# A change to a kernel

A Trainium2 kernel in raw Bass. Each change is traced through the code before it is run; then its result is given, and at the end why.

## The inputs

From the reference program:

~~~python
kernel_name = 'mk_adaln_d2_jaxref_r8_f9ac0c'
~~~

The reference program's inputs, by name, type and shape:

~~~text
L0_attn_J: float32 [4, 1024, 128]
L0_attn_W_Q: float32 [128, 128]
L0_attn_W_K: float32 [128, 128]
L0_attn_gamma: float32 [128]
L0_attn_beta: float32 [128]
L0_ffn_gate_w: float32 [8, 128]
L0_ffn_gate_b: float32 [8]
L0_ffn_w1: float32 [8, 128, 512]
L0_ffn_b1: float32 [8, 512]
L0_ffn_w2: float32 [8, 512, 128]
L0_ffn_b2: float32 [8, 128]
L0_c: float32 [4, 128]
L0_wmod: float32 [128, 768]
L1_attn_W_emb: float32 [2048, 128]
L1_attn_W_anchor: float32 [64, 64]
L1_attn_W_out: float32 [128, 1024]
L1_attn_b_out: float32 [128]
L1_ffn_w1_w: float32 [512, 128]
L1_ffn_w1_s: float32 [512]
L1_ffn_w2_w: float32 [512, 128]
L1_ffn_w2_s: float32 [512]
L1_ffn_h1_w: float32 [512, 512]
L1_ffn_h1_s: float32 [512]
L1_ffn_h2_w: float32 [512, 512]
L1_ffn_h2_s: float32 [512]
L1_ffn_w3_w: float32 [128, 512]
L1_ffn_w3_s: float32 [128]
L1_c: float32 [4, 128]
L1_wmod: float32 [128, 768]
~~~

## The kernel

This version passes the check below. Parts that the changes do not touch are left out, as marked.

~~~python
import itertools
from contextlib import ExitStack
import concourse.bass as bass
from concourse import mybir
ALU = mybir.AluOpType
ACT = mybir.ActivationFunctionType
F32 = mybir.dt.float32
F32R = mybir.dt.float32r
I32 = mybir.dt.int32
U32 = mybir.dt.uint32
X = mybir.AxisListType.X
B, N, D = 4, 1024, 128
T = N // 128
# ... lines 14 to 26 left out
NROW = 5
R_GG, R_GBETA, R_GB0, R_C1A1, R_SA1 = range(NROW)
# ... lines 29 to 33 left out
    def __init__(self, sem, jobs, by=1):
        self.sem, self.jobs, self.by = sem, list(jobs), by
# ... lines 36 to 49 left out
        self.sem, self.jobs = sem, list(jobs)
        self.at = {job: i for i, job in enumerate(self.jobs)}
        self.raised = 0
    def done(self, job):
        return self.sem, self.at[job] + 1
# ... lines 55 to 58 left out
def build(nc, ins, out):
    ctx = ExitStack()
    with ctx:
        def sb(name, shape, dt=F32):
            return ctx.enter_context(nc.sbuf_tensor(name, shape, dt))
        def sem(name):
            return ctx.enter_context(nc.semaphore(name))
        def f(ap):
            return ap.bitcast(F32)
        xa = sb("xa", [128, B, T, 128])
# ... lines 69 to 75 left out
        rows = sb("rows", [128, B, NROW, 128])
# ... lines 77 to 109 left out
        LNS = ("L0a", "L0i", "L0b", "L1a", "L1b")
# ... lines 111 to 113 left out
        nmr = {k: sb(f"nmr_{k}", [128, B, T]) for k in ("L0a", "L0b")}
# ... lines 115 to 150 left out
        w_oa = at("w_oa", 94, [128, H, 128])
        a_raw = at("a_raw", 0, [128, H * A])
        oh_f = at("oh_f", 48, [32, 1024])
        tri_f = at("tri_f", 52, [128, 128])
        ones_f = at("ones_f", 53, [128, 128])
        zeros = at("zeros", 54, [128, GT, 128])
        z = at("z", 56, [128, 2, T, 128])
        h0T = at("h0T", 64, [128, 2, G, GW])
        h0 = at("h0", 72, [128, T, 128])
        pm = at("pm", 76, [128, 2, 128])
        pcat = at("pcat", 77, [128, 2, 128])
        zb = at("zb", 80, [128, 2, T, 128])
        h1T = at("h1T", 88, [128, 2, G, GW])
        h1 = at("h1", 96, [128, 2, T, 128])
        wm = at("wm", 80, [128, 2, 768])
        mod = at("mod", 88, [128, 2, 6, 128])
        all_rows = at("all_rows", 96, [128, NROW, 128])
        work = at("work", 99, [128, 4, 128])
        gb_rows = at("gb_rows", 101, [128, 2, 128])
        wkq = at("wkq", 102, [128, 2, 128])
        first_rows = at("first_rows", 103, [128, 2, 128])
        wbuf = at("wbuf", 56, [128, 3, 2, 2, 512], F32R)
        xs = at("xs", 80, [128, 3, GT, 128])
        ysb = at("ysb", 86, [128, 2, GT, 128])
        yT = at("yT", 90, [128, 2, GW])
        ended = at("ended", 72, [128, NT, E])
        ended_at = at("ended_at", 79, [128, NT, E])
        mpick = at("mpick", 73, [128, NT, HC, E])
        mcnt = at("mcnt", 76, [128, E])
        mten = at("mten", 77, [128, 8, NT])
        mcmp = at("mcmp", 78, [128, E, E])
        moved = at("moved", 64, [128, B * TOP_K * T, E])
        movedf = at("movedf", 67, [128, B * TOP_K * T])
        hn = at("hn", 56, [128, T, 128])
        misc = at("misc", 60, [128, 2, GW])
        tmp = at("tmp", 64, [128, 2, GW])
        cmat = at("cmat", 68, [128, AC, 128])
        xb = at("xb", 72, [128, 2, T, 128])
        yb = at("yb", 80, [128, TOP_K, T, 128])
        ps = ctx.enter_context(nc.psum_tensor("ps", [128, 8, 512], F32))
        scratch = nc.dram_tensor("rows_by_batch", (B, NROW * 128), F32, kind="Internal").ap()
        wsplit = nc.dram_tensor("w_split", (E, 128, 2048), F32, kind="Internal").ap()
        disp = nc.dram_tensor("rows_by_expert", (DUMMY + GW, 128), F32, kind="Internal").ap()
        ydisp = nc.dram_tensor("y_by_expert", (NT * GW, 128), F32, kind="Internal").ap()
        gs2, ts, cs, bs, tiles_ = range(G), range(T), range(HC), range(B), range(NT)
        bgs = [(b, g) for b in bs for g in gs2]
        l_mod, l_mod1, l_ln, l_small, l_rows, l_rows1, l_scr, l_ffn, l_emb, l_dummy, l_pad = (sem(n) for n in
            ("mod_loaded", "mod1_loaded", "gamma_beta_loaded", "small_loaded", "rows_loaded", "rows1_loaded", "rows_written",
             "ffn_loaded", "emb_loaded", "dummy_written", "pads_written"))
        l_x = [sem(f"x_loaded{b}") for b in bs]
        l_w = [sem(f"w_loaded{q}") for q in range(4)]
        w_stored = [sem(f"w_stored{q}") for q in range(4)]
        scattered = [sem(f"scattered{b}") for b in bs]
        u_pool, u_silu = sem("consts_made"), sem("silu_made")
# ... lines 205 to 210 stand in the diff
        pe_zT, pe_h0 = Once(sem("pe_zT"), bgs), Once(sem("pe_h0"), bgs)
        pe_gram, pe_P = Once(sem("pe_gram"), bs), Once(sem("pe_P"), bs)
        pe_raw, pe_jn = Once(sem("pe_raw"), bgs), Once(sem("pe_jn"), bgs)
        pe_zbT, pe_h1 = Once(sem("pe_zbT"), bgs), Once(sem("pe_h1"), bgs)
        pe_gate, pe_rank, pe_cnt = Once(sem("pe_gate"), bs), Once(sem("pe_rank"), bs), sem("pe_cnt")
        act_z, act_zb = Once(sem("act_z"), bgs[1:]), Once(sem("act_zb"), bgs[1:])
        dve_z = Once(sem("dve_z"), ["z", "zb"])
        act_h0T, act_h0 = Once(sem("act_h0T"), bgs), Once(sem("act_h0"), bgs)
        act_h1T, act_h1 = Once(sem("act_h1T"), bgs), Once(sem("act_h1"), bgs)
        act_gs, act_th = Once(sem("act_gs"), bs), Once(sem("act_th"), bs)
        dve_var = {k: Once(sem(f"dve_var_{k}"), bs) for k in ("L0a", "L0i", "L0b")}
        dve_nmr = {k: Once(sem(f"dve_nmr_{k}"), bs) for k in ("L0a", "L0b")}
        POOL_ROOTS = {"L0a": 3, "L0i": 2, "L0b": 1}
        pool_rs = {k: Once(sem(f"pool_rs_{k}"), range(n)) for k, n in POOL_ROOTS.items()}
        dve_pm, dve_pcat = Once(sem("dve_pm"), bs), Once(sem("dve_pcat"), bs)
        dve_x1 = Once(sem("dve_x1"), bgs)
        dve_gt, dve_gap, dve_sel, dve_w = (Once(sem(n), bs) for n in ("dve_gt", "dve_gap", "dve_sel", "dve_w"))
        dve_rank, dve_pos = Once(sem("dve_rank"), bs), Once(sem("dve_pos"), bs)
        dve_tot, dve_meta, dve_ypos = Once(sem("dve_tot"), bs), sem("dve_meta"), sem("dve_ypos")
        jcs = [(j, c) for j in tiles_ for c in cs]
        m_w = [sem(f"m_w{s}") for s in range(3)]
        m_x = [sem(f"m_x{s}") for s in range(3)]
        y_stored = [sem(f"y_stored{s}") for s in range(2)]
        mp_x, mp_f, mp_s, mp_y = (Once(sem(n), o) for n, o in
                                  (("mp_x", tiles_), ("mp_f", jcs), ("mp_s", tiles_), ("mp_y", tiles_)))
        ma_hi, ma_gelu, ma_y = (Once(sem(n), o) for n, o in (("ma_hi", tiles_), ("ma_gelu", jcs), ("ma_y", tiles_)))
        md_lo, md_split, md_y = (Once(sem(n), o) for n, o in (("md_lo", tiles_), ("md_split", jcs), ("md_y", tiles_)))
        def loaded(sems, j):
            return sems[j % len(sems)], 16 * (j // len(sems) + 1)
        out_stored = [[sem(f"out_stored{i}{g}") for g in gs2] for i in range(2)]
        gathered = [sem(f"gathered{g}") for g in gs2]
        pe_res = Events(sem("pe_res"), [("A", 0), ("h3T", 0), ("A", 1), ("h3T", 1), ("F", 0), ("F", 1)])
        pe_h2T = Events(sem("pe_h2T"), gs2)
        pe_logits = Events(sem("pe_logits"), ts)
        pe_maxT = Events(sem("pe_maxT"), ts)
        pe_shift = Events(sem("pe_shift"), ts)
        pe_z = Events(sem("pe_z"), ts)
        pe_attnT = Events(sem("pe_attnT"), [(t, h) for t in ts for h in range(2)])
        pe_fin = Events(sem("pe_fin"), ["s"] + [("C", j) for j in range(4)] + [("O", g) for g in gs2])
        def ffn_jobs(g, part):
            if part == "ab":
                return [(g, k, c) for c in cs for k in "ab"]
            return [(g, part)] if part == "y" else [(g, part, c) for c in cs]
        ffn_order = [(0, "ab"), (0, "h1"), (1, "ab"), (0, "h2"), (1, "h1"), (0, "y"), (1, "h2"), (1, "y")]
        pe_ffn = Events(sem("pe_ffn"), [j for o in ffn_order for j in ffn_jobs(*o)])
        act_hi = Events(sem("act_hi"), [(g, c) for g in gs2 for c in cs])
        act_y0 = Events(sem("act_y0"), gs2)
        act_hT = Events(sem("act_hT"), gs2)
        act_maxT = Events(sem("act_maxT"), ts)
        act_exp = Events(sem("act_exp"), ts)
        act_attnT = Events(sem("act_attnT"), [(t, h) for t in ts for h in range(2)])
        act_zs = Events(sem("act_zs"), ["z"])
        act_y = Events(sem("act_y"), [("A", 0), ("A", 1), ("F", 0), ("F", 1)])
        act_h3T = Events(sem("act_h3T"), gs2)
# ... lines 265 to 298 left out
        def z_done(b, g):
            return act_z.done((b, g)) if b or g else dve_z.done("z")
# ... lines 301 to 310 left out
        def over_tiles(row, b, n):
            return rows[:, b, row, :].unsqueeze(1).broadcast_to([128, n, 128])
# ... lines 313 to 316 left out
        def _(sp):
# ... lines 318 to 323 left out
            load(xa[:, 0], by_tile(ins["x"][0]), l_x[0])
            load(wm[:, 1, :], ins["wmod"][:, 768:1536], l_mod1)
            load(gb_rows[0:B, 0, :], ins["gamma"].partition_broadcast(B), l_ln)
            load(gb_rows[0:B, 1, :], ins["beta"].partition_broadcast(B), l_ln)
# ... lines 328 to 331 left out
            for b in range(1, B):
                load(xa[:, b], by_tile(ins["x"][b]), l_x[b])
# ... lines 334 to 337 left out
            for i, s in enumerate((l_rows, l_rows1)):
# ... lines 339 to 404 left out
        @block.gpsimd
        def _(pool):
            gp = nc.gpsimd
            gp.memset(ident[:, :], 0.0).then_inc(u_pool, 1)
            gp.memset(ones[:, :], 1.0).then_inc(u_pool, 1)
            gp.memset(ones_f[:, :], 1.0).then_inc(u_pool, 1)
            gp.memset(neghalf[:, :], -0.5).then_inc(u_pool, 1)
            gp.memset(oh_f[:, :], 0.0).then_inc(u_pool, 1)
            pool.wait_ge(u_pool, 5)
            gp.affine_select(out=ident[:, :], in_=ident[:, :], compare_op=ALU.not_equal, fill=1.0, base=0,
                             pattern=[[-1, 128]], channel_multiplier=1).then_inc(u_pool, 1)
            gp.affine_select(out=tri_f[:, :], in_=ones_f[:, :], compare_op=ALU.is_gt, fill=0.0, base=0,
                             pattern=[[1, 128]], channel_multiplier=-1).then_inc(u_pool, 1)
            for base in (0, -H):
                v = oh_f[:, :].rearrange("p (h a) -> p h a", h=H)
                gp.affine_select(out=v, in_=v, compare_op=ALU.not_equal, fill=1.0, base=base,
                                 pattern=[[-1, H], [0, A]], channel_multiplier=1).then_inc(u_pool, 1)
                pool.wait_ge(u_pool, 8 if base == 0 else 9)
            gp.memset(zeros[:, :, :], 0.0).then_inc(u_pool, 1)
            def rstd(k, b):
                pool.wait_ge(*dve_var[k].done(b))
                gp.tensor_tensor(rs[k][:, b, :], ve[k][:, :], neghalf[:, :], ALU.pow)\
                    .then_inc(*pool_rs[k].raise_(b))
            def scatter(b, part):
                pool.wait_ge(*act_h1.done((b, 1)))
                pool.wait_ge(*dve_pos.done(b))
                for t in part:
                    for k in range(TOP_K):
                        gp.indirect_dma_start(disp, bass.IndirectOffsetOnAxis(pos[:, b, k, t:t + 1].bitcast(U32), 0),
                                              h1[:, b % 2, t, :], None).then_inc(scattered[b], 16)
            done = [0]
            def settled(ins_):
                done[0] += 1
                ins_.then_inc(pool_mod, 1)
                pool.wait_ge(pool_mod, done[0])
            def modulation(l):
                pool.wait_ge(*act_raw.done(l))
                mj = mod[0:B, l].rearrange("p (a j) d -> p j a d", a=2)
                w_ = work[0:B]
                settled(gp.tensor_scalar(mj[:, 1], mj[:, 1], 1.0, None, ALU.add))
                settled(gp.tensor_scalar(w_[:, 0:2, :], mj[:, 2], 0.0, 2.0, ALU.is_ge, ALU.mult))
                settled(gp.tensor_scalar(w_[:, 0:2, :], w_[:, 0:2, :], -1.0, None, ALU.add))
                settled(gp.tensor_tensor(w_[:, 2:4, :], w_[:, 0:2, :], mj[:, 2], ALU.mult))
                settled(gp.tensor_scalar(w_[:, 2:4, :], w_[:, 2:4, :], 0.25, None, ALU.max))
                settled(gp.tensor_tensor(mj[:, 2], w_[:, 0:2, :], w_[:, 2:4, :], ALU.mult))
            r_ = all_rows[0:B]
            rstd("L0a", 0)
            modulation(0)
            pool.wait_ge(l_ln, 32)
            settled(gp.tensor_tensor(r_[:, R_GG, :], mod[0:B, 0, 2, :], gb_rows[0:B, 0, :], ALU.mult))
            gp.tensor_tensor(r_[:, R_GBETA, :], mod[0:B, 0, 2, :], gb_rows[0:B, 1, :], ALU.mult)\
                .then_inc(*pool_rows.raise_(0))
            rstd("L0a", 1)
            modulation(1)
# ... lines 459 to 466 stand in the diff
                for t, k in places:
                    g = t // GT
                    if b and (t, k) == (g * GT, 0):
                        pool.wait_ge(*dve_comb.now(g, b - 1))
                    gp.indirect_dma_start(yb[:, k, t, :], None, ydisp,
                                          bass.IndirectOffsetOnAxis(ypos[:, b, k, t:t + 1].bitcast(U32), 0))\
                        .then_inc(gathered[g], 16)
            def rstd1(k, g, b):
                pool.wait_ge(*var[k].now(g, b))
                gp.tensor_tensor(rs[k][:, 0, g * GT:(g + 1) * GT], ve[k][:, g * GT:(g + 1) * GT], neghalf[:, 0:GT],
                                 ALU.pow).then_inc(*root[k].raise_(g))
            def modulate(g, b):
                pool.wait_ge(*norm["L1a"].now(g, b))
                h = hn[:, g * GT:(g + 1) * GT, :]
                gp.tensor_tensor(h, h, over_tiles(R_C1A1, b, GT), ALU.mult).then_inc(*pool_mul.raise_(g))
                pool.wait_ge(*pool_mul.now(g, b))
                gp.tensor_tensor(h, h, over_tiles(R_SA1, b, GT), ALU.add).then_inc(*pool_h.raise_(g))
            pool.wait_ge(dve_ypos, 1)
            pool.wait_ge(y_stored[0], 16 * ((NT + 1) // 2))
            pool.wait_ge(y_stored[1], 16 * (NT // 2))
            places = [(t, k) for t in ts for k in range(TOP_K)]
            gather(0, places)
            for g in gs2:
                rstd1("L1a", g, 0)
                modulate(g, 0)
            for b in bs:
                more = b + 1 < B
                pool.wait_ge(*dve_rec.now(0, b))
                asum = misc[:, :, :].rearrange("p a n -> p (a n)")
                gp.tensor_tensor(misc[:, :, :].rearrange("p k (h a) -> p (k h) a", a=A),
                                 ring[:, 0:2, :].rearrange("p k (h a) -> p (k h) a", a=A),
                                 lrec[:, :].unsqueeze(2).broadcast_to([128, H, A]), ALU.mult)\
                    .then_inc(*pool_attn0.raise_(0))
                if more:
                    gather(b + 1, places[0:2])
                for t in range(1, T):
                    pool.wait_ge(*dve_attn.now(t, b))
                    if t == 1:
                        pool.wait_ge(*pe_attnT.now((0, 1), b))
                    else:
                        pool.wait_ge(*pool_asum.now(t - 1, b))
                    gp.tensor_tensor(asum, asum, ring[:, 2 * (t % 2):2 * (t % 2) + 2, :]
                                     .rearrange("p a n -> p (a n)"), ALU.add).then_inc(*pool_asum.raise_(t))
                    if more and t < T - 2:
                        gather(b + 1, places[2 * t:2 * t + 2])
                if more:
                    gather(b + 1, places[2 * (T - 2):])
                if more:
                    for g in gs2:
                        rstd1("L1a", g, b + 1)
                for g in gs2:
                    rstd1("L1b", g, b)
                if more:
                    pool.wait_ge(*dve_split.now((1, "ab", HC - 1), b))
# ... lines 521 to 523 left out
        def _(act):
# ... lines 525 to 546 left out
            def z_made(b):
                if b >= 2:
                    act.wait_ge(*pe_zT.done((b - 2, 1)))
                normalize("L0a", xa[:, b], z[:, b % 2], b, act_z)
            def zb_made(b):
                if b >= 2:
                    act.wait_ge(*pe_zbT.done((b - 2, 1)))
                normalize("L0b", xa[:, b], zb[:, b % 2], b, act_zb)
# ... lines 555 to 566 left out
                if b:
                    act.wait_ge(*pe_P.done(b - 1))
                copy(gs[:, :], ps[:, 1, 0:128]).then_inc(*act_gs.raise_(b))
            def h1T_out(b, g):
                act.wait_ge(*pe_zbT.done((b, g)))
                if b >= 2:
                    act.wait_ge(*pe_gate.done(b - 2))
                    act.wait_ge(*pe_h1.done((b - 2, 1)))
                from_psum(7, h1T[:, b % 2, g, :], act_h1T, (b, g), ACT.Identity, scale=col(C1B0, b), bias=col(SB0, b))
            def h1_out(b, g):
                act.wait_ge(*pe_h1.done((b, g)))
                if b == 0:
                    act.wait_ge(l_scr, 2 * 16)
                if b >= 2:
                    act.wait_ge(scattered[b - 2], TOP_K * T * 16)
                from_psum(7, h1[:, b % 2, g * GT:(g + 1) * GT, :].rearrange("p t d -> p (t d)"), act_h1, (b, g))
            def tanh(b):
                act.wait_ge(*dve_gap.done(b))
                if b:
                    act.wait_ge(*dve_w.done(b - 1))
                sc.activation(th[:, :], gap[:, :], ACT.Tanh, scale=0.5).then_inc(*act_th.raise_(b))
            def raw_out(l):
                act.wait_ge(*pe_setup.done(f"raw{l}"))
                for j in range(2):
                    last = copy(mod[0:B, l, 3 * j:3 * j + 3, :].rearrange("p j d -> p (j d)"), ps[0:B, 2 + 2 * l + j, 0:384])
                last.then_inc(*act_raw.raise_(l))
            act.wait_ge(l_mod, 32)
            sc.activation(silu[:, :], silu[:, :], ACT.Silu).then_inc(u_silu, 1)
            act.wait_ge(u_pool, 5)
            load_table(ACT.Tanh)
            def first_half(b):
                for g in gs2:
                    h0T_out(b, g)
                for g in gs2:
                    h0_out(b, g)
                gram_out(b)
            raw_out(0)
            z_made(0)
            raw_out(1)
            act.wait_ge(*dve_setup.done("modt0"))
            first_half(0)
            z_made(1)
            first_half(1)
            act.wait_ge(*dve_setup.done("modt"))
            for b in bs:
                zb_made(b)
                for g in gs2:
                    h1T_out(b, g)
                if 0 < b < B - 2:
                    z_made(b + 2)
                for g in gs2:
                    h1_out(b, g)
                tanh(b)
                if b == 0:
# ... lines 621 to 627 stand in the diff
                copy(w[:, 0, :], ffn_raw[:, at_:at_ + n]).then_inc(*f_hi.raise_(i))
            def x_hi(j):
                act.wait_ge(*mp_x.done(j))
                if j >= 2:
                    act.wait_ge(*mp_f.done((j - 2, HC - 1)))
                from_psum(0, hT[:, j % 2, 0, :], ma_hi, j)
            def gelu(j, c):
                act.wait_ge(*mp_f.done((j, c)))
                if j:
                    act.wait_ge(*md_split.done((j - 1, c)))
                bias = b1sel[:, j, c:c + 1]
                if c in ACT_HI:
                    if j >= 2:
                        act.wait_ge(*mp_s.done(j - 2))
                    sc.activation(ring[:, c, :], ps[:, 2 + c, :], ACT.Gelu, bias=bias)
                    from_psum(2 + c, hid[:, j % 2, c, 0, :], ma_gelu, (j, c), ACT.Gelu, bias=bias)
                else:
                    from_psum(2 + c, ring[:, c, :], ma_gelu, (j, c), ACT.Gelu, bias=bias)
            def y_out(j):
                act.wait_ge(*mp_s.done(j))
                if j >= 2:
                    act.wait_ge(*mp_y.done(j - 2))
                from_psum(6 + j % 2, yT[:, j % 2, :], ma_y, j, ACT.Identity, bias=b2sel[:, j:j + 1], scale=1.0)
            load_table(ACT.Gelu)
            act.wait_ge(f_lo, 4)
            act.wait_ge(dve_meta, 1)
            x_hi(0)
            for j in range(NT + 2):
                if j >= 2:
                    y_out(j - 2)
                for c in cs:
                    if j < NT:
                        gelu(j, c)
                    if c == 2 and j + 1 < NT:
                        x_hi(j + 1)
            def gates_scaled(b, g):
                act.wait_ge(gathered[g], 16 * TOP_K * GT * (b + 1))
                for t in range(g * GT, (g + 1) * GT):
                    last = sc.activation(yb[:, 0, t, :], yb[:, 0, t, :], ACT.Copy, scale=wgt[:, b, 0, t:t + 1])
                last.then_inc(*act_y0.raise_(g))
            def hT_attn(b, g):
                act.wait_ge(*pe_h2T.now(g, b))
                act.wait_ge(*pe_logits.before(T - 1, b))
                from_psum(g, hTa[:, 0, g, :], act_hT, g)
            def attnT_out(t, b):
                if t == 0:
                    act.wait_ge(*pe_ffn.before((1, "y"), b))
                for h in range(2):
                    act.wait_ge(*pe_attnT.now((t, h), b))
                    copy(attnT[:, 4 * h:4 * h + 4, t * 128:(t + 1) * 128],
                         ps[:, h, :].rearrange("p (k n) -> p k n", k=4)).then_inc(*act_attnT.raise_((t, h)))
            def hidden(g, part, b, midway=None):
                dst = hset(sets[g, part])
                def rounded_product(c):
# ... lines 682 to 788 left out
                    load_table(ACT.Exp)
                    maxT_out(0, b + 1)
                out_y(1, b)
        @block.vector
        def _(dve):
            v = nc.vector
            flat = "p a n -> p (a n)"
            first, second = [sem("dve_chain_a"), 0], [sem("dve_chain_b"), 0]
            chains = {"setup": first, "rows": first, "experts": first, **{b: second for b in bs}}
            def settle(own, ins_):
                chain = chains[own]
                chain[1] += 1
                ins_.then_inc(chain[0], 1)
                dve.wait_ge(chain[0], chain[1])
            def settle_alone(own, ins_):
                settle(own, ins_)
                v.memset(pad[:, :], 0.0)
            def norm_stats(own, k, at_, srcs):
                n = len(srcs)
                for i, s in enumerate(srcs):
                    last = v.bn_stats(stats[:, i, :], s)
                settle_alone(own, last)
                for i in range(n):
                    last = v.bn_aggr(mv[k][:, at_ + i, :], stats[:, i, :])
                settle(own, last)
                return v.tensor_scalar(ve[k][:, at_:at_ + n], mv[k][:, at_:at_ + n, 1], EPS, None, ALU.add)
            def split(own, dst_hi, dst_lo, src, ev, job):
                settle(own, v.tensor_copy(dst_hi, src))
                v.tensor_tensor(dst_lo, src, f(dst_hi), ALU.subtract).then_inc(*ev.raise_(job))
            def over_e(ap):
                return ap.unsqueeze(2).broadcast_to([128, T, E])
            def over_t(ap):
                return ap.unsqueeze(1).broadcast_to([128, T, E])
            def over_j(ap, n=E):
                return ap.unsqueeze(1).broadcast_to([128, NT, n])
            def inverse_root(k, b):
                own, y, v_ = "rows", rs[k][:, b, :], ve[k][:, :]
                dve.wait_ge(*dve_var[k].done(b))
                settle(own, v.tensor_scalar(y.bitcast(I32), v_.bitcast(I32), -0.5, ROOT_BITS, ALU.mult, ALU.add))
                for _ in range(3):
                    settle(own, v.tensor_tensor(newton[:, 0, :], y, v_, ALU.mult))
                    settle(own, v.scalar_tensor_tensor(newton[:, 1, :], newton[:, 0, :], -0.5, y, ALU.mult, ALU.mult))
                    settle(own, v.scalar_tensor_tensor(y, newton[:, 1, :], 1.5, y, ALU.add, ALU.mult))
            def norm_ready(k, b):
                if b >= POOL_ROOTS[k]:
                    inverse_root(k, b)
                minus_mean(k, b)
            def half_normalized(k, dst, job):
                for t in range(GT):
                    last = v.tensor_scalar(dst[:, 0, t, :], xa[:, 0, t, :], mv[k][:, t, 0:1], rs[k][:, 0, t:t + 1],
                                           ALU.subtract, ALU.mult)
                last.then_inc(*dve_z.raise_(job))
            def beta(b):
                dve.wait_ge(*act_z.done((b, 1)))
# ... lines 843 to 850 stand in the diff
                norm_stats("rows", "L0a", 0, [xa[:, b, t, :] for t in ts]).then_inc(*dve_var["L0a"].raise_(b))
            def minus_mean(k, b):
                if b < POOL_ROOTS[k]:
                    dve.wait_ge(*pool_rs[k].done(b))
                v.scalar_tensor_tensor(nmr[k][:, b, :], mv[k][:, :, 0], -1.0, rs[k][:, b, :], ALU.mult, ALU.mult)\
                    .then_inc(*dve_nmr[k].raise_(b))
            def centred(b):
                own = "rows"
                dve.wait_ge(*pe_P.done(b))
                if b >= 2:
                    dve.wait_ge(*pe_jn.done((b - 2, 1)))
                v.scalar_tensor_tensor(pm[:, b % 2, :], ps[:, 1, 128:256], D ** -0.5, ident[:, :], ALU.mult, ALU.add)\
                    .then_inc(*dve_pm.raise_(b))
# ... lines 864 to 869 stand in the diff
            def jn(t, bank):
                return ps[:, bank + t // GT, (t % GT) * 128:(t % GT + 1) * 128]
            def inner_stats(b):
                for g in gs2:
# ... lines 874 to 879 stand in the diff
                    dve.wait_ge(*pe_jn.done((b, g)))
                    for t in range(g * GT, (g + 1) * GT):
                        last = v.scalar_tensor_tensor(xa[:, b, t, :], jn(t, 4), rs["L0i"][:, b, t:t + 1], xa[:, b, t, :],
                                                      ALU.mult, ALU.add)
                    last.then_inc(*dve_x1.raise_((b, g)))
                dve.wait_ge(*dve_x1.done((b, 1)))
            def second_stats(b):
                v.memset(pad[:, :], 0.0)
                norm_stats("rows", "L0b", 0, [xa[:, b, t, :] for t in ts]).then_inc(*dve_var["L0b"].raise_(b))
            def choose(b):
                own = "rows"
                dve.wait_ge(*pe_gate.done(b))
                v.tensor_tensor(gt[:, :, :], ps[:, 6, GATES].rearrange("p (t e) -> p t e", t=T), over_t(gateb[:, :]),
                                ALU.add).then_inc(*dve_gt.raise_(b))
                dve.wait_ge(*dve_gt.done(b))
                settle(own, v.tensor_reduce(best[:, 0, :], gt[:, :, :], X, ALU.max))
                for k, src in enumerate((gt, g2)):
                    settle(own, v.tensor_tensor(eq[:, :, :], src[:, :, :], over_e(best[:, 2 * k, :]), ALU.is_equal))
                    settle(own, v.tensor_tensor(eq[:, :, :], eq[:, :, :], over_t(order[:, :]), ALU.mult))
                    settle(own, v.tensor_reduce(best[:, 2 * k + 1, :], eq[:, :, :], X, ALU.max))
                    settle(own, v.tensor_tensor(chosen[:, b, k], eq[:, :, :], over_e(best[:, 2 * k + 1, :]), ALU.is_equal))
                    if k == 0:
                        settle(own, v.scalar_tensor_tensor(g2[:, :, :], chosen[:, b, 0], TAKEN, gt[:, :, :], ALU.mult, ALU.add))
                        settle(own, v.tensor_reduce(best[:, 2, :], g2[:, :, :], X, ALU.max))
                        if b:
                            dve.wait_ge(*act_th.done(b - 1))
                        v.tensor_tensor(gap[:, :], best[:, 0, :], best[:, 2, :], ALU.subtract).then_inc(*dve_gap.raise_(b))
                v.tensor_tensor(sel[:, :, :], chosen[:, b, 0], chosen[:, b, 1], ALU.add).then_inc(*dve_sel.raise_(b))
                dve.wait_ge(*dve_sel.done(b))
            def totals(b):
                settle("rows", v.tensor_reduce(tsum[:, :], f(sel[:, :, :]).rearrange("p t e -> p e t"), X, ALU.add))
                dve.wait_ge(*pe_rank.done(b))
                v.tensor_tensor(tot[:, :], f(tot[:, :]), tsum[:, :], ALU.add).then_inc(*dve_tot.raise_(b))
            def weights(b):
                dve.wait_ge(*act_th.done(b))
                v.tensor_scalar(wgt[:, b, 0, :], th[:, :], 0.5, 0.5, ALU.mult, ALU.add)
                v.tensor_scalar(wgt[:, b, 1, :], th[:, :], -0.5, 0.5, ALU.mult, ALU.add).then_inc(*dve_w.raise_(b))
            def positions(b):
                own = "rows"
                dve.wait_ge(*pe_rank.done(b))
                v.tensor_tensor(rank[:, :, :], ps[:, 6, RANKS].rearrange("p (t e) -> p t e", t=T), over_t(erow[:, :]),
                                ALU.add).then_inc(*dve_rank.raise_(b))
                dve.wait_ge(*dve_rank.done(b))
                settle(own, v.tensor_tensor(place[:, :, :, :], chosen[:, b],
                                            rank[:, :, :].unsqueeze(1).broadcast_to([128, TOP_K, T, E]), ALU.mult))
                settle(own, v.tensor_reduce(posf[:, b], place[:, :, :, :], X, ALU.add))
                v.tensor_copy(pos[:, b], posf[:, b]).then_inc(*dve_pos.raise_(b))
            def plan_tiles():
                own = "rows"
                dve.wait_ge(pe_cnt, 1)
                settle(own, v.tensor_copy(mcnt[:, :], ps[:, 6, COUNTS]))
                v.tensor_tensor(padrow[:, :], mcnt[:, :], erow[:, :], ALU.add)
                settle(own, v.tensor_tensor(mcmp[:, :, :], mcnt[:, :].unsqueeze(2).broadcast_to([128, E, E]),
                                            thr[:, :].unsqueeze(1).broadcast_to([128, E, E]), ALU.is_gt))
                settle(own, v.tensor_reduce(mten[:, 0, 0:E], mcmp[:, :, :], X, ALU.add))
                settle(own, v.tensor_tensor(mcmp[:, :, :], mten[:, 0, 0:E].unsqueeze(1).broadcast_to([128, E, E]),
                                            upto[:, :, :], ALU.mult))
                settle(own, v.tensor_reduce(mten[:, 1, 0:E], mcmp[:, :, :], X, ALU.add))
# ... lines 938 to 940 left out
                v.tensor_reduce(mten[:, 2, :], ended[:, :, :], X, ALU.add)
# ... lines 942 to 945 left out
                settle(own, v.scalar_tensor_tensor(mten[:, 6, :], mten[:, 5, :], float(GW), mten[:, 4, :],
                                                   ALU.mult, ALU.add))
# ... lines 948 to 955 left out
                                            .broadcast_to([128, NT, HC, E]), ALU.mult))
                v.tensor_reduce(b1sel[:, :, :], mpick[:, :, :, :], X, ALU.add)
                settle(own, v.tensor_tensor(ended_at[:, :, :], ended[:, :, :], over_j(b2[:, :]), ALU.mult))
                v.tensor_reduce(b2sel[:, :], ended_at[:, :, :], X, ALU.add).then_inc(dve_meta, 1)
            def y_positions():
                own = "rows"
                first_tile, n = mten[:, 1, 0:E], B * TOP_K * T
                settle(own, v.tensor_tensor(mcnt[:, :], first_tile, mten[:, 0, 0:E], ALU.subtract))
                settle(own, v.scalar_tensor_tensor(mcnt[:, :], mcnt[:, :], float(GW), erow[:, :], ALU.mult, ALU.subtract))
                settle(own, v.tensor_tensor(moved[:, :, :], chosen[:, :, :, :, :].rearrange("p b k t e -> p (b k t) e"),
                                            mcnt[:, :].unsqueeze(1).broadcast_to([128, n, E]), ALU.mult))
                settle(own, v.tensor_reduce(movedf[:, :], moved[:, :, :], X, ALU.add))
                settle(own, v.tensor_tensor(movedf[:, :], movedf[:, :], posf[:, :, :, :].rearrange("p b k t -> p (b k t)"),
                                            ALU.add))
                v.tensor_copy(ypos[:, :, :, :].rearrange("p b k t -> p (b k t)"), movedf[:, :]).then_inc(dve_ypos, 1)
            def remainders(q, i):
                dve.wait_ge(*w_hi.done(q))
                v.tensor_tensor(parts[q % 2][:, :, i, 1, :], raw[q % 2][:, i], f(parts[q % 2][:, :, i, 0, :]),
                                ALU.subtract).then_inc(w_lo[q], 1)
            first_stats(0)
            dve.wait_ge(*pe_setup.done("cols0"))
            pt = ps[:, 1, 0:2 * B].rearrange("p (j b) -> p b j", b=B)
            v.tensor_scalar(modt[:, :, C1A0], pt[:, :, 0], 1.0, None, ALU.add)
            v.tensor_copy(modt[:, :, SA0], pt[:, :, 1]).then_inc(*dve_setup.raise_("modt0"))
            norm_ready("L0a", 0)
            half_normalized("L0a", z, "z")
            dve.wait_ge(*pe_setup.done("ww"))
            v.tensor_copy(wwt[:, :], ps[:, 6, 0:128]).then_inc(*dve_setup.raise_("wwt"))
            dve.wait_ge(u_pool, 9)
            v.tensor_copy(ltri[:, :], tri_f[:, :])
            v.tensor_copy(ones_r[:, :], ones_f[:, :]).then_inc(*dve_setup.raise_("consts"))
            first_stats(1)
            dve.wait_ge(*pe_setup.done("rows"))
            v.tensor_copy(first_rows[:, :, :].rearrange("p r d -> p (r d)"), ps[:, 6, 0:256])\
                .then_inc(*dve_setup.raise_("rows"))
            dve.wait_ge(*dve_setup.done("rows"))
            centred(0)
            norm_ready("L0a", 1)
            beta(0)
            inner_stats(0)
            dve.wait_ge(l_small, 8 * 16)
            dve.wait_ge(*pe_setup.done("cols"))
            pt = ps[:, 6, 0:6 * B].rearrange("p (j b) -> p b j", b=B)
            v.tensor_copy(modt[:, :, C1B0:GA1 + 1], pt[:, :, 0:3])
            v.tensor_scalar(modt[:, :, GABO], pt[:, :, 2], bout[:, :], None, ALU.mult)
            v.tensor_copy(modt[:, :, C1B1:SB1 + 1], pt[:, :, 3:5])
            v.tensor_scalar(modt[:, :, GBS3], pt[:, :, 5], fs[:, 4 * HC:4 * HC + 1], None, ALU.mult).then_inc(*dve_setup.raise_("modt"))
            settle("setup", v.tensor_copy(jv[:, :], ps[:, 6, 128:160]))
            residual_1(0)
            second_stats(0)
            v.tensor_scalar(order[:, :], jv[:, 0:E], -1.0, float(E), ALU.mult, ALU.add)
            v.tensor_scalar(erow[:, :], jv[:, 0:E], float(REGION), None, ALU.mult)
            v.tensor_scalar(thr[:, :], jv[:, 0:E], float(GW), None, ALU.mult)
            v.tensor_scalar(tot[:, :], jv[:, 0:E], 0.0, None, ALU.mult)
# ... lines 1010 to 1022 stand in the diff
            for b in bs:
                if b:
                    totals(b - 1)
                    weights(b - 1)
                if b == 1:
# ... lines 1028 to 1035 stand in the diff
                    inner_stats(b + 1)
                    inverse_root("L0i", b + 1)
                    residual_1(b + 1)
                choose(b)
# ... lines 1040 to 1053 stand in the diff
                w, at_, n = L1_PARTS[i]
                dve.wait_ge(*f_hi.done(i))
                v.tensor_tensor(w[:, 1, :], ffn_raw[:, at_:at_ + n], f(w[:, 0, :]), ALU.subtract).then_inc(f_lo, 1)
            def x_lo(j):
                dve.wait_ge(*ma_hi.done(j))
                v.tensor_tensor(hT[:, j % 2, 1, :], ps[:, 0, :], f(hT[:, j % 2, 0, :]), ALU.subtract)\
                    .then_inc(*md_lo.raise_(j))
            def split_expert(j, c):
                dve.wait_ge(*ma_gelu.done((j, c)))
                if j >= 2 and c == 0:
                    dve.wait_ge(*mp_s.done(j - 2))
                hi, lo = hid[:, j % 2, c, 0, :], hid[:, j % 2, c, 1, :]
                if c in ACT_HI:
                    v.tensor_tensor(lo, ring[:, c, :], f(hi), ALU.subtract).then_inc(*md_split.raise_((j, c)))
                else:
                    split("experts", hi, lo, ring[:, c, :], md_split, (j, c))
            def y_rows(j):
                dve.wait_ge(*mp_y.done(j))
                if j >= 2:
                    dve.wait_ge(*loaded(y_stored, j - 2))
                v.tensor_copy(ysb[:, j % 2].rearrange("p t d -> p (t d)"), ps[:, 1, :]).then_inc(*md_y.raise_(j))
            x_lo(0)
            for j in range(NT + 2):
                for c in cs:
                    if j < NT:
                        split_expert(j, c)
                    if c == 2 and j + 1 < NT:
                        x_lo(j + 1)
                    if c == 2 and j >= 2:
                        y_rows(j - 2)
            def combine(b, g):
                own, t_ = b, slice(g * GT, (g + 1) * GT)
                dve.wait_ge(*act_y0.now(g, b))
                for t in range(g * GT, (g + 1) * GT):
                    last = v.scalar_tensor_tensor(yb[:, 0, t, :], yb[:, 1, t, :], wgt[:, b, 1, t:t + 1], yb[:, 0, t, :],
                                                  ALU.mult, ALU.add)
                settle(own, last)
                settle(own, v.tensor_tensor(yb[:, 0, t_, :], yb[:, 0, t_, :], over_tiles(R_GB0, b, GT), ALU.mult))
                if b >= 2:
                    dve.wait_ge(out_stored[b % 2][g], 16 * (b // 2))
                v.tensor_tensor(xb[:, b % 2, t_, :], yb[:, 0, t_, :], xa[:, b, t_, :], ALU.add)\
                    .then_inc(*dve_comb.raise_(g))
                dve.wait_ge(*dve_comb.now(g, b))
                stats_of("L1a", g, b)
            def stats_of(k, g, b):
                v.memset(pad[:, :], 0.0)
                norm_stats(b, k, g * GT, [xb[:, b % 2, t, :] for t in range(g * GT, (g + 1) * GT)])\
                    .then_inc(*var[k].raise_(g))
            def normalized(k, g, b):
                dve.wait_ge(*root[k].now(g, b))
                for i in range(GT):
                    t = g * GT + i
                    dst = hn[:, t, :] if k == "L1a" else misc[:, g, i * 128:(i + 1) * 128]
                    last = v.tensor_scalar(dst, xb[:, b % 2, t, :], mv[k][:, t, 0:1], rs[k][:, 0, t:t + 1],
                                           ALU.subtract, ALU.mult)
                last.then_inc(*norm[k].raise_(g))
            def residual(p, g, bank, b):
                x_ = xb[:, b % 2, g * GT:(g + 1) * GT, :]
                dve.wait_ge(*pe_res.now((p, g), b))
                v.tensor_tensor(x_, x_, ps[:, bank, :].rearrange("p (t d) -> p t d", t=GT), ALU.add)\
# ... lines 1114 to 1140 left out
            def sums(t, b):
# ... lines 1142 to 1144 left out
                settle(b, v.tensor_reduce(lsum[:, :], exponentials(t), X, ALU.add))
# ... lines 1146 to 1151 left out
            def hidden(g, part, b, midway=None):
# ... lines 1153 to 1162 left out
                for c in cs:
                    dve.wait_ge(*act_ffn.now((g, part, c), b))
                    if part == "ab":
# ... lines 1166 to 1168 left out
                        elif g:
# ... lines 1170 to 1193 left out
            settle("rows", v.tensor_reduce(flag[:, :], ps[0:1, 0, 0:128], X, ALU.max))
            settle("rows", v.tensor_scalar(flag[:, :], flag[:, :], 0.0, None, ALU.is_gt))
# ... lines 1196 to 1264 left out
        def _(pe):
# ... lines 1266 to 1280 left out
            def z_transposed(b, g):
# ... lines 1282 to 1284 left out
                elif b:
# ... lines 1286 to 1315 left out
            def jn_raw(b):
                pe.wait_ge(*dve_pm.done(b))
                if b:
                    pe.wait_ge(*dve_var["L0i"].done(b - 1))
# ... lines 1320 to 1660 left out
def kernel(**inputs):
# ... lines 1662 to 1673 left out
    arrays = {
        "x": c(i["L0_attn_J"]),
        "W_Q": c(i["L0_attn_W_Q"]), "W_K": c(i["L0_attn_W_K"]),
        "gamma": c(i["L0_attn_gamma"]), "beta": c(i["L0_attn_beta"]),
# ... lines 1678 to 1699 left out
~~~

## The check

Each version is built for the chip and then run in the instruction-level simulator with its race detector on. The run must end, and the outputs must be finite and agree with the reference within bounds. A version can fail by a data race, a semaphore race, a deadlock, NaN or inf, wrong values, a read of memory that it has not written, or a refusal by the build. The simulator fills memory that was never written with NaN and refuses most reads of bytes that still belong to an earlier tile.

## Change 1, to the kernel above

~~~diff
--- before.py
+++ after.py
@@ -205,6 +205,7 @@
         pe_setup = Once(sem("pe_setup"), ["cols0", "raw0", "raw1", "ww", "rows", "cols"])
         dve_setup = Once(sem("dve_setup"), ["modt0", "wwt", "consts", "rows", "modt", "jv"])
         act_raw, pool_rows, pool_mod = Once(sem("act_raw"), range(2)), Once(sem("pool_rows"), range(2)), sem("pool_mod")
+        pool_beta = sem("pool_beta")
         w_hi, w_lo = Once(sem("w_hi"), range(4)), [sem(f"w_lo{q}") for q in range(4)]
         f_hi, f_lo = Once(sem("f_hi"), range(4)), sem("f_lo")
         u_emb, u_anch, u_anch_hi, u_vout = (sem(n) for n in ("emb_made", "anch_made", "anch_hi", "vout_made"))
@@ -459,8 +460,13 @@
             settled(gp.tensor_copy(r_[:, R_GB0, :], mod[0:B, 0, 5, :]))
             settled(gp.tensor_copy(r_[:, R_C1A1, :], mod[0:B, 1, 1, :]))
             gp.tensor_copy(r_[:, R_SA1, :], mod[0:B, 1, 0, :]).then_inc(*pool_rows.raise_(1))
-            for k, b in (("L0i", 0), ("L0b", 0), ("L0i", 1), ("L0a", 2)):
-                rstd(k, b)
+            rstd("L0i", 0)
+            rstd("L0b", 0)
+            pool.wait_ge(l_rows, 16)
+            pool.wait_ge(*act_z.done((1, 1)))
+            gp.tensor_tensor(xa[:, 1], xa[:, 1], over_tiles(R_GBETA, 1, T), ALU.add).then_inc(pool_beta, 1)
+            rstd("L0a", 2)
+            rstd("L0i", 1)
             for b in bs:
                 scatter(b, ts)
             def gather(b, places):
@@ -621,7 +627,7 @@
                     z_made(b + 2)
                 if b + 2 < B:
                     first_half(b + 2)
-                for q in ((0,), (1,), (2, 3), ())[b]:
+                for q in ((0,), (1,), (2,), (3,))[b]:
                     expert_hi(q)
             act.wait_ge(l_ffn, 16)
             for i, (w, at_, n) in enumerate(L1_PARTS):
@@ -843,8 +849,6 @@
                 if b == 0:
                     dve.wait_ge(*dve_z.done("z"))
                 row = over_tiles(R_GBETA, b, T) if b else first_rows[:, 1, :].unsqueeze(1).broadcast_to([128, T, 128])
-                if b == 1:
-                    dve.wait_ge(l_rows, 16)
                 settle("rows", v.tensor_tensor(xa[:, b], xa[:, b], row, ALU.add))
             def first_stats(b):
                 dve.wait_ge(l_x[b], 16)
@@ -864,6 +868,8 @@
                 dve.wait_ge(*dve_pm.done(b))
                 settle(own, v.tensor_reduce(pmean[:, :], pm[:, b % 2, :], X, ALU.add))
                 settle(own, v.tensor_scalar(pmean[:, :], pmean[:, :], -1.0 / D, None, ALU.mult))
+                if b == 1:
+                    dve.wait_ge(l_rows, 16)
                 v.scalar_tensor_tensor(pcat[:, b % 2, :], pm[:, b % 2, :], pmean[:, :],
                                        rows[:, b, R_GG, :] if b else first_rows[:, 0, :], ALU.add, ALU.mult)\
                     .then_inc(*dve_pcat.raise_(b))
@@ -874,6 +880,8 @@
                     dve.wait_ge(*pe_raw.done((b, g)))
                 norm_stats("rows", "L0i", 0, [jn(t, 2) for t in ts]).then_inc(*dve_var["L0i"].raise_(b))
             def residual_1(b):
+                if b == 1:
+                    dve.wait_ge(pool_beta, 1)
                 if b < POOL_ROOTS["L0i"]:
                     dve.wait_ge(*pool_rs["L0i"].done(b))
                 for g in gs2:
@@ -1010,13 +1018,12 @@
             v.tensor_tensor(upto[:, :, :], jv[:, 0:E].unsqueeze(1).broadcast_to([128, E, E]),
                             jv[:, 0:E].unsqueeze(2).broadcast_to([128, E, E]), ALU.is_le).then_inc(*dve_setup.raise_("jv"))
             dve.wait_ge(*dve_setup.done("jv"))
-            beta(1)
             norm_ready("L0b", 0)
             half_normalized("L0b", zb, "zb")
             centred(1)
-            inner_stats(1)
             v.tensor_copy(onehot[:, :], oh_f[:, :])
             first_stats(2)
+            inner_stats(1)
             def both(q):
                 for i in range(2):
                     remainders(q, i)
@@ -1028,8 +1035,8 @@
                     first_stats(3)
                     norm_ready("L0a", 3)
                 if b == B - 1:
+                    both(1)
                     both(2)
-                    both(3)
                 if b and b + 1 < B:
                     centred(b + 1)
                     beta(b + 1)
@@ -1040,14 +1047,15 @@
                 if b == 0:
                     norm_ready("L0a", 2)
                     residual_1(1)
-                elif b + 1 < B:
-                    both(b - 1)
+                elif b == 1:
+                    both(0)
                 positions(b)
                 if b + 1 < B:
                     second_stats(b + 1)
                     norm_ready("L0b", b + 1)
             totals(B - 1)
             weights(B - 1)
+            both(3)
             plan_tiles()
             y_positions()
             for i in range(4):
~~~

### Trace

1. The hunks, in order.
 - Semaphores: one new name, `pool_beta`.
 - Pool: the loop of four `rstd` calls (L0i 0, L0b 0, L0i 1, L0a 2) becomes L0i 0, L0b 0, waits on `l_rows` and `act_z`, an in-place add on `xa[:, 1]`, L0a 2, L0i 1.
 - ACT: `expert_hi` goes from (0),(1),(2,3),() to (0),(1),(2),(3) over b.
 - DVE `beta`: the `l_rows` wait for b == 1 is removed.
 - DVE `centred`: an `l_rows` wait is added for b == 1, before `pcat`.
 - DVE `residual_1`: a `pool_beta` wait is added for b == 1.
 - DVE main line: `beta(1)` is removed, and `inner_stats(1)` moves after `first_stats(2)`.
 - DVE loop: `both(1)`, `both(2)` at b = 3, `both(0)` at b = 1, `both(3)` after `weights(B - 1)`.

2. Semaphore supply. The printed declarations before the left-out lines 265 to 298 add up to roughly 127. The two `dve_chain` names and perhaps one per left-out line give about 165, against the 256 on the core, of which some are reserved. One more likely fits, subject to those unseen lines.

3. Legality of the Pool add. Operands are `xa[:, 1]`, shape [128, T, 128], and `over_tiles(R_GBETA, 1, T)`, a stride-0 broadcast of `rows[:, 1, 1, :]`, same shape. Both are SBUF fp32, so the rule that GpSimd cannot touch PSUM is not met. Pool already does the same form in `modulate`. Input and output have identical patterns, so the in-place form reads each element before writing it.

4. Who else touches `xa[:, 1]` before the add? The load goes to `l_x[1]`; `first_stats(1)` reads it on DVE; `z_made(1)` reads it on ACT. Pool waits on `act_z.done((1, 1))`. That Once lists (0,1),(1,0),(1,1), so the value is 3. ACT makes z from `nmr` and `rs` of batch 1; `minus_mean("L0a", 1)` follows `first_stats(1)`, whose `bn_stats` are settled by a chain wait, and which began with `dve.wait_ge(l_x[b], 16)`. `normalize` itself is left out, but the removed `beta(1)` relied on `act_z.done((1, 1))` for the same ACT reads. Load, DVE reads and ACT reads all precede the Pool write, through waits and not through issue order.

5. Who reads it after? `residual_1(1)` reads and writes `xa[:, 1]`; it now has `dve.wait_ge(pool_beta, 1)` at its head. `second_stats(1)` comes after that on DVE. `zb_made(1)` on ACT needs statistics L0b of batch 1, made after `residual_1(1)`. Between the old place of `beta(1)` and this wait, DVE runs `norm_ready("L0b", 0)`, `half_normalized` (batch 0), `centred(1)`, the copy into `onehot`, `first_stats(2)`, `inner_stats(1)` (PSUM banks 2 and 3), `choose(0)`, `norm_ready("L0a", 2)`. None names `xa[:, 1]`. The semaphore has one increment and one wait value.

6. The removed `l_rows` wait covered two reads of batch 1: `rows[:, 1, R_GBETA]` in `beta(1)` and later `rows[:, 1, R_GG]` in `centred(1)`. The first is on Pool, behind `pool.wait_ge(l_rows, 16)`. The second has its own new wait directly before the `scalar_tensor_tensor`. Batches 2 and 3 read after that on DVE. The other removed wait, `act_z.done((1, 1))`, is carried by Pool.

7. Can the Pool waits close a cycle? `l_rows` needs `pool_rows` 0, raised before on Pool; DVE formerly stood at the same wait before doing L0b 0, so it cannot depend on later DVE work. `act_z` 3 needs ACT through `first_half(0)` and `z_made(1)`, DVE through `norm_ready("L0a", 1)`, and `rstd("L0a", 1)` from Pool, printed earlier. `first_half(0)` runs off modt0, z and PE work. Its PE internals are left out, but ACT had to get through it before `beta(1)` in the old order too. `rstd("L0i", 0)` and `rstd("L0b", 0)`, which DVE wants before `centred(1)`, now stand before the waits. No cycle.

8. Reordered roots. Pool: L0a 2, then L0i 1. DVE produces `dve_var["L0a"]` 2 in `first_stats(2)` and then `dve_var["L0i"]` 1 in `inner_stats(1)`; it consumes L0a 2 in `norm_ready`, then L0i 1 in `residual_1(1)`. The orders agree. With the old Pool order it would also close, since both variances precede both consumers. Within each Once the raises stay 0, 1, 2.

9. Does moving `first_stats(2)` up overwrite something live? It writes `stats`, `mv["L0a"]`, `ve["L0a"]`. Pool read `ve["L0a"]` for batch 1 before `norm_ready("L0a", 1)` passed its wait; `mv` was last read there by DVE. `stats` is last read by `bn_aggr`, settled. Then `inner_stats(1)` uses `mv["L0i"]` and `ve["L0i"]`; batch 0 of `ve` was read by Pool, and of `mv` by DVE, before `residual_1(0)` passed its wait. `first_stats(2)` waits only for `l_x[2]`, loaded early by SP, so PE waiting for `dve_var["L0i"]` is delayed, not blocked.

10. Weight splits, first trips. ACT b=0 makes `w_hi` 0, b=1 makes 1; DVE b=1 does `both(0)` after `choose(1)` and `residual_1`. ACT's `expert_hi(0)` follows `tanh(0)` and `first_half(2)`; the latter needs z of batch 2, from `norm_ready("L0a", 2)` in DVE b=0. That precedes `both(0)`. It closes.

11. Middle trip. ACT b=2 does `expert_hi(2)` after `tanh(2)`. Slot 0 of `raw` and `parts` must be free, which needs `both(0)` and its store. Suppose SP loads part 2 only after storing part 1: that needs `both(1)`, now first at DVE b=3. DVE gets there through `choose(2)`, `positions(2)`, `norm_ready("L0b", 3)`, `totals(2)`, `weights(2)`; the last needs `act_th` 2, raised before `expert_hi(2)`. `both(1)` needs `w_hi` 1 from ACT b=1. So even this strict SP order moves on, and `both(2)` comes after `both(1)`.

12. Last trip. ACT b=3 does `tanh(3)` (needs `choose(3)`, after `both(2)`) and then `expert_hi(3)`, slot 1, free after `both(1)`. DVE does `both(3)` after `weights(3)`, needing `w_hi` 3; `act_th` 3 is already out. Could ACT write over `parts` early? Not before DVE has read it: `x_hi(0)` follows `act.wait_ge(dve_meta, 1)`, which DVE raises in `plan_tiles`, after `both(3)`; that wait alone does not cover the store of part 3. The raises of `w_hi` keep the order 0,1,2,3.

13. SP's own waits (lines 339 to 404) and the body of `expert_hi` are left out. A load that reuses `raw[1]`, or an SP command needed by choose/positions of batch 3 and standing behind `w_lo[3]`, cannot be excluded from the printed text. `scatter` is issued by Pool, so no printed need points there.

14. Weighing. No fault follows from the printed lines. The riskiest new access is the Pool write of `xa[:, 1]`; it is closed before by `act_z.done((1, 1))` and after by `dve.wait_ge(pool_beta, 1)`. The arithmetic is the same sum, made after z and before the residual. The later `both(3)` is the remaining uncertainty, through unseen SP lines. A pass is expected.

Verdict before the run: it passes the check (chance of passing: 83 in 100).

### Result

The version passed the check.

## Why change 1 passed

A near version failed with a data race:

~~~text
RaceCondition: Single-core race (core 0)
READ(rows) without proper synchronization with prior op WRITE(rows) that updates rows_loaded to 16, but this READ only waited on rows_loaded >= 0. The prior op is SDMA packets on HWDGE queue of SP (qSPDynamicHW) engines 0,1,2,3,4,5,6,7,8,9,10,11,12,13,14,15 (#20 on engine 0).
Prior Instruction I-165 :  SP DMACopy wait:S[rows_written]>=16 out=[dt.float32@rows_set:[[2560, 128], [640, 4], [1, 256]]] in=[dt.float32@rows_by_batch_set:[[0, 128], [640, 4], [1, 256]]] queue=qSPDynamicHW mode=Copy oob_is_err=True cce_op=AluOpType.bypass single_packet=False ant_dge_precooked=True  update:S[rows_loaded]+=16
[cut]
~~~

From that version to this one:

~~~diff
--- before.py
+++ after.py
@@ -869,4 +869,6 @@
                 settle(own, v.tensor_reduce(pmean[:, :], pm[:, b % 2, :], X, ALU.add))
                 settle(own, v.tensor_scalar(pmean[:, :], pmean[:, :], -1.0 / D, None, ALU.mult))
+                if b == 1:
+                    dve.wait_ge(l_rows, 16)
                 v.scalar_tensor_tensor(pcat[:, b % 2, :], pm[:, b % 2, :], pmean[:, :],
                                        rows[:, b, R_GG, :] if b else first_rows[:, 0, :], ALU.add, ALU.mult)\
@@ -1038,5 +1040,4 @@
                 if b and b + 1 < B:
                     centred(b + 1)
-                    dve.wait_ge(l_rows, 16)
                     beta(b + 1)
                     inner_stats(b + 1)
~~~

The easiest place to break was the first DVE read of `rows`. With `beta(1)` gone from DVE, its wait on `l_rows` went too. That wait had also protected the later read of `rows[:, b, R_GG, :]` in `centred(1)`.

Here `centred` has its own `dve.wait_ge(l_rows, 16)` for b == 1, directly before the `scalar_tensor_tensor` that reads the row. The Pool add waits on `l_rows` separately. DVE meets `pool_beta` only in `residual_1(1)`, after `centred(1)`, so the Pool wait cannot protect that read.

The near version placed the DVE wait in the loop, after `centred(b + 1)` and first reached at b = 1, when `centred(1)` had long been issued. Its message reports a READ of `rows` that "only waited on rows_loaded >= 0" against SP DMA I-165. The printed part does not name the reader. The two versions differ only in where DVE waits on `l_rows`, and `centred(1)` is the first DVE read of `rows` that the near version leaves ahead of that wait.

The rule comes from the message and from the Trainium skill on DMA: data has landed only when the full completion increment has arrived, so the reading engine needs a wait ordered before its read.

The `xa[:, 1]` update holds as well: `act_z.done((1, 1))`, value 3, stands before the Pool write, and `dve.wait_ge(pool_beta, 1)` before DVE's next use.

On a chip. No chip run of this version is shown, and a pass in the simulator leaves that open.

The trace in hindsight. The forecast was right. 

Step 6 decided the case: it listed both batch 1 reads that the removed `l_rows` wait had covered and found a wait for each, which is exactly where the near version failed. Steps 4 and 5 closed the ordering of the `xa[:, 1]` write. Recounts agree: the printed declarations give 127 semaphores without `pool_beta`, and `act_z` reaches 3 at (1, 1).

Steps 2, 4, 7, 9, 11, 12 and 13 leaned in part on left-out lines, among them `normalize`, the body of `expert_hi` and the SP and PE commands. The pass settles, for the simulator, the doubts about the semaphore supply and about SP standing behind the later `both(3)`.

To carry over. When a computation moves to another engine and takes its DMA wait along, list every later read on the old engine that the wait also covered, and check that each still has a wait, or a chain of waits, placed before it.
